# A change to a kernel

A Trainium2 kernel in Tile. Each change is traced through the code before it is run; then its result is given, and at the end why.

## The inputs

From the reference program:

~~~python
kernel_name = 'mk_adj_resnorm_d2_adj_512_7a4ee6'
def setup_inputs(seed: int = 0):
    np.random.seed(seed)
    _w = jnp.asarray
    def _rec_inputs():
        import jax
        import jax.numpy as jnp
        _gk = jax.random.key(seed)
        x = -0.0002928 + 1 * jax.random.normal(jax.random.fold_in(_gk, 1), (128, 128, 512), jnp.float32)
        _a = jax.random.bernoulli(jax.random.fold_in(_gk, 2), 0.125, (128, 128))
        _af = _a.astype(jnp.float32)
        adj = _af
        return x, adj
    x, adj = _rec_inputs()
    def _L0_gnn_setup():
        import jax, jax.numpy as jnp
        import numpy as np
        B, N, D, H = (4, 2048, 512, 8)
        HD = D // H
        key = jax.random.key(seed)
        ks = jax.random.split(key, 10)
        x = jax.random.normal(ks[0], (B, N, D), dtype=jnp.float32)
        adj = (jax.random.uniform(ks[1], (N, N)) < 0.1).astype(jnp.float32)
        s = 1.0 / np.sqrt(D)
        Wq = jax.random.normal(ks[2], (D, D), dtype=jnp.float32) * s
        Wk = jax.random.normal(ks[3], (D, D), dtype=jnp.float32) * s
        Wv = jax.random.normal(ks[4], (D, D), dtype=jnp.float32) * s
        Wo = jax.random.normal(ks[5], (D, D), dtype=jnp.float32) * s
        bq = jnp.zeros((D,), jnp.float32)
        bk = jnp.zeros((D,), jnp.float32)
        bv = jnp.zeros((D,), jnp.float32)
        bo = jnp.zeros((D,), jnp.float32)
        return {'x': x, 'adj': adj, 'Wq': Wq, 'bq': bq, 'Wk': Wk, 'bk': bk, 'Wv': Wv, 'bv': bv, 'Wo': Wo, 'bo': bo}
    _L0_gnn_all = _L0_gnn_setup()
    _L0_gnn_in = {k: v for k, v in _L0_gnn_all.items() if k in ('Wq', 'bq', 'Wk', 'bk', 'Wv', 'bv', 'Wo', 'bo', )}
    del _L0_gnn_all
    def _L1_gnn_setup():
        import jax, jax.numpy as jnp
        import numpy as np
        ALPHA = 0.2
        key = jax.random.key(seed)
        k0, k1, k2, k3 = jax.random.split(key, 4)
        B, N, C, F = (64, 1024, 512, 512)
        x = jax.random.normal(k0, (B, N, C), dtype=jnp.float32)
        W = jax.random.normal(k1, (C, F), dtype=jnp.float32) * (1.414 / np.sqrt(C + F))
        a = jax.random.normal(k2, (2 * F, 1), dtype=jnp.float32) * (1.414 / np.sqrt(2 * F + 1))
        beta = jnp.ones((1,), dtype=jnp.float32)
        mask = (jax.random.uniform(k3, (N, N)) < 0.3).astype(jnp.float32)
        return {'x': x, 'W': W, 'a': a, 'beta': beta, 'mask': mask}
    _L1_gnn_all = _L1_gnn_setup()
    _L1_gnn_in = {k: v for k, v in _L1_gnn_all.items() if k in ('W', 'a', 'beta', )}
    del _L1_gnn_all
    return {
        "x": x,
        "adj": adj,
        "L0_gnn_Wq": _L0_gnn_in["Wq"],
        "L0_gnn_bq": _L0_gnn_in["bq"],
        "L0_gnn_Wk": _L0_gnn_in["Wk"],
        "L0_gnn_bk": _L0_gnn_in["bk"],
        "L0_gnn_Wv": _L0_gnn_in["Wv"],
        "L0_gnn_bv": _L0_gnn_in["bv"],
        "L0_gnn_Wo": _L0_gnn_in["Wo"],
        "L0_gnn_bo": _L0_gnn_in["bo"],
        "L1_gnn_W": _L1_gnn_in["W"],
        "L1_gnn_a": _L1_gnn_in["a"],
        "L1_gnn_beta": _L1_gnn_in["beta"],
    }
~~~

## The kernel

This version passes the check below. Parts that the changes do not touch are left out, as marked.

~~~python
from contextlib import ExitStack
import concourse.bass as bass
import concourse.tile as tile
from concourse import mybir
from concourse.masks import make_identity
from concourse._compat import with_exitstack
F32 = mybir.dt.float32
AF = mybir.ActivationFunctionType
ALU = mybir.AluOpType
AX = mybir.AxisListType
P = 128
Q = 32
EPS = 1e-5
ALPHA = 0.2
NEG = 1000000000.0
STEP = 72.624
@with_exitstack
def gnn_two_layers(
    ctx: ExitStack,
    tc: tile.TileContext,
    x: bass.AP,
    adj: bass.AP,
    wq: bass.AP,
    bq: bass.AP,
    wk: bass.AP,
    bk: bass.AP,
    wv: bass.AP,
    bv: bass.AP,
    wo: bass.AP,
    bo: bass.AP,
    w1: bass.AP,
    a1: bass.AP,
    beta: bass.AP,
    out: bass.AP,
):
    nc = tc.nc
    B, N, D = x.shape
    H = 8
    HD = D // H
    NC = D // P
    HP = H // 2
    G = 2
    NG = B // G
    HF = D // 2
    SCALE = 1.0 / HD**0.5
    assert N == P and NC == 2 * G and HP == NC
    cpool = ctx.enter_context(tc.tile_pool(name="const", bufs=1))
    grp = ctx.enter_context(tc.tile_pool(name="grp", bufs=2))
    wk2 = ctx.enter_context(tc.tile_pool(name="wk2", bufs=2))
    st = ctx.enter_context(tc.tile_pool(name="st", bufs=6))
    ps_mm = ctx.enter_context(tc.tile_pool(name="ps_mm", bufs=8, space=bass.MemoryType.PSUM))
    scr = ctx.enter_context(tc.tile_pool(name="scr", bufs=4, space=bass.MemoryType.DRAM))
    def load_blocks(g):
        if g == 1:
            t = wk2.tile([P, H, N], F32, tag="attnT", name="xblk_1")
            t = t.rearrange("p (t b) d -> p t b d", t=G)
        else:
            t = grp.tile([P, G, 4, P], F32, tag="xb", name=f"xblk_{g}", bufs=1)
        for a in range(4):
            (nc.scalar if g < 2 and a >= 2 else nc.sync).dma_start(
                out=t[a * Q : (a + 1) * Q].rearrange("r t b d -> r (t b) d"),
                in_=x[g * G : (g + 1) * G, :, a * P : (a + 1) * P].rearrange(
                    "t (b r) d -> r (t b) d", r=Q
                ),
            )
        return t
    def load_x(b):
        t = wk2.tile([P, D], F32, tag="x", name=f"x_{b}", bufs=4)
        nc.sync.dma_start(out=t, in_=x[b])
        return t
    def turned(name):
        return cpool.tile([P, NC, D], F32, tag=name, name=name)
    def load_turned(t, src):
        nc.sync.dma_start(out=t, in_=src.rearrange("(p m) f -> p m f", m=NC))
    def broadcast(pool, src, n, name):
        t = pool.tile([P, n], F32, tag=name, name=f"{name}_in")
        nc.gpsimd.dma_start(out=t, in_=src.rearrange("(o n) -> o n", o=1).broadcast_to([P, n]))
        return t
    wv_sb, wq_sb, wk_sb = turned("wv_sb"), turned("wq_sb"), turned("wk_sb")
    xblk, xn = {0: load_blocks(0), 1: load_blocks(1)}, {}
    bias_rows = cpool.tile([3 * NC, P], F32, tag="bias_rows", name="bias_rows")
    for i, src in enumerate((bq, bk, bv)):
        nc.scalar.dma_start(
            out=bias_rows[i * NC : (i + 1) * NC], in_=src.rearrange("(c p) -> c p", p=P)
        )
    load_turned(wq_sb, wq)
    wo_sb = cpool.tile([P, NC, D], F32, tag="wo_sb", name="wo_sb")
    w1_sb = cpool.tile([P, NC, D], F32, tag="w1_sb", name="w1_sb")
    def load_weight(t, src):
        nc.sync.dma_start(out=t, in_=src.rearrange("(c p) f -> p c f", p=P))
    def load_again(t, src):
        nc.sync.dma_start(
            out=t[:, :2, :], in_=src[: 2 * P].rearrange("(c p) f -> p c f", p=P)
        )
    ident = cpool.tile([P, P], F32, tag="ident", name="ident")
    make_identity(nc, ident)
    def keep_busy(n, name):
        t = ps_mm.tile([P, P], F32, tag="mm", name=name)
        for _ in range(n):
            nc.tensor.matmul(t, ident, ident, start=True, stop=True)
        return t
    early = keep_busy(20, "early")
    nc.tensor.transpose(early[:, : 3 * NC], bias_rows, ident[: 3 * NC, : 3 * NC])
    bias_c = cpool.tile([P, 3 * NC], F32, tag="bias_c", name="bias_c")
    nc.scalar.copy(bias_c, early[:, : 3 * NC])
    mhalf = cpool.tile([P, G], F32, tag="mhalf", name="mhalf")
    nc.gpsimd.memset(mhalf, -0.5)
    bq_c, bk_c, bv_c = (bias_c[:, i * NC : (i + 1) * NC] for i in range(3))
    s2_in = [cpool.tile([P, Q], F32, tag=f"s2_in{k}", name=f"s2_in{k}") for k in range(2)]
    for t in s2_in:
        nc.gpsimd.memset(t, 0.0)
    adj_sb = cpool.tile([P, N], F32, tag="adj_sb", name="adj_sb")
    later = {}
    def load_later():
        nc.gpsimd.dma_start(out=adj_sb, in_=adj)
        later["beta"] = broadcast(cpool, beta, 1, "beta_b")
        later["bo"] = broadcast(cpool, bo, D, "bo_b")
        for j in range(2):
            a_j = a1[j * D : (j + 1) * D].rearrange("f o -> (f o)")
            later["a", j] = broadcast(wk2, a_j, D, "uf")
    amask = cpool.tile([P, N], F32, tag="amask", name="amask")
    def make_mask():
        nc.vector.tensor_scalar(amask, adj_sb, 1.0, NEG, ALU.subtract, ALU.mult)
    beta_i = cpool.tile([P, P], F32, tag="beta_i", name="beta_i")
    def make_beta():
        nc.vector.tensor_scalar(beta_i, ident, later["beta"], None, ALU.mult)
    wa_row = [cpool.tile([P, D], F32, tag=f"wa_row{j}", name=f"wa_row{j}") for j in range(2)]
    wa_col = cpool.tile([P, 2, NC], F32, tag="wa_col", name="wa_col")
    def wa_column(j, c):
        t = wk2.tile([P, D], F32, tag="u", name=f"wa_t_{j}_{c}", bufs=1)
        nc.vector.scalar_tensor_tensor(
            t, w1_sb[:, c, :], 1.0, later["a", j], ALU.mult, ALU.mult,
            accum_out=wa_col[:, j, c : c + 1],
        )
    wa_ps = {}
    def wa_turn(j):
        wa_ps[j] = ps_mm.tile([P, NC, P], F32, tag="mm", name=f"pwa_{j}")
        for c in range(NC):
            nc.tensor.transpose(
                wa_ps[j][:, c, :], wa_col[:, j, c : c + 1].broadcast_to([P, P]), ident
            )
    def wa_centre(j):
        mean = st.tile([P, 1], F32, tag="wm", name=f"wa_mean_{j}")
        row = wa_row[j]
        nc.vector.tensor_copy(row, wa_ps[j].rearrange("p c n -> p (c n)"))
        nc.vector.reduce_sum(mean, row, axis=AX.X)
        nc.vector.tensor_scalar(mean, mean, 1.0 / D, None, ALU.mult)
        nc.vector.tensor_scalar(row, row, mean, None, ALU.subtract)
    left = {}
    W_SB = {"q": wq_sb, "k": wk_sb, "v": wv_sb, "w": wo_sb, "h": w1_sb}
    sums = {}
    def load_k_and_v():
        nc.vector.memset(wk_sb[:, 0, :1], 0.0)
        load_turned(wk_sb, wk)
        load_turned(wv_sb, wv)
    def weight_sum(name, n, eng):
        w_sb = W_SB[name]
        a11, a21 = w_sb[:, :2, :HF], w_sb[:, :2, HF:]
        a12, a22 = w_sb[:, 2:, :HF], w_sb[:, 2:, HF:]
        if name not in sums:
            sums[name] = cpool.tile([P, 3, G, HF], F32, tag=f"s_{name}", name=f"s_{name}")
        s2, s3, s4 = (sums[name][:, i] for i in range(3))
        left[name] = {1: a11, 2: a12, 3: s4, 4: a22, 5: a21, 6: s2, 7: s3}
        if n == 3:
            eng.tensor_tensor(s3, a11, a21, ALU.subtract)
        elif n == 1:
            eng.tensor_tensor(a21, a21, a22, ALU.add)
        elif n == 2:
            eng.tensor_tensor(s2, a21, a11, ALU.subtract)
        else:
            eng.tensor_tensor(s4, a12, s2, ALU.subtract)
    tx, qT, kT, vb, y, hp, main, side, oT, zT, xr = ({} for _ in range(11))
    BIAS = {"q": bq_c, "k": bk_c}
    OUT = {"q": qT, "k": kT, "v": vb, "w": y, "h": hp}
    xT_all = cpool.tile([P, NC, G, 2, N], F32, tag="xT", name="xT")
    xs_all = cpool.tile([P, 4, 2, 2, N], F32, tag="tx", name="tx")
    def turn_x(g, t):
        nc.vector.transpose(
            xT_all[:, :, t, g % 2, :].rearrange("p m (b r) -> p b m r", r=Q),
            xblk[g][:, t].rearrange("p b (c m) -> p b m c", c=Q),
        )
    def x_blocks(slots):
        s = slice(slots, slots + 1) if isinstance(slots, int) else slice(0, 2)
        b = [xT_all[:, 2 * h : 2 * h + 2, j, s] for h in range(2) for j in range(G)]
        t = [xs_all[:, i, :, s] for i in range(4)]
        b11, b12, b21, b22, t1, t2, t3, t4 = (a.rearrange("p c s n -> p c (s n)") for a in b + t)
        return b11, b12, b21, b22, (t1, t2, t3, t4)
    def part(name, g, k):
        i = int(k[1]) - 1
        if name in "qkvx":
            b11, b12, b21, b22, t = x_blocks(None if name in "qk" else g % 2)
            return t[i] if k[0] == "t" else {"b11": b11, "b12": b12, "b21": b21, "b22": b22}[k]
        if k[0] == "b":
            src = (oT if name == "w" else zT)[g * G + int(k[2]) - 1]
            return src[:, 2 * i : 2 * i + 2]
        if (name, g) not in tx:
            tx[name, g] = grp.tile([P, 4, 2, N], F32, tag=f"t{name}", name=f"t{name}_{g}", bufs=1)
        return tx[name, g][:, i]
    def block_sum(name, g, n):
        to, a, b = {
            1: ("t1", "b12", "b11"), 2: ("t2", "b22", "t1"), 3: ("t3", "b22", "b12"),
            4: ("t4", "b21", "t2"),
        }[n]
        nc.gpsimd.tensor_tensor(part(name, g, to), part(name, g, a), part(name, g, b), ALU.subtract)
    def factor(name, g, n):
        return part(name, g, ("b11", "b21", "b22", "t4", "t1", "t2", "t3")[n - 1])
    two = {}
    def region(name, g, n):
        if n in (7, 4):
            return side[name, g]
        if name in "qk":
            return (two if n == 2 else main)[name, g]
        return main[name, g][:, 1 if n == 2 else 0]
    def product(name, g, n):
        first = n in (1, 7) or (n == 2 and name in "qk")
        if first:
            t = ps_mm.tile([P, 2, HF], F32, tag="mm", name=f"p{n}{name}_{g}")
            if n == 7:
                side[name, g] = t if name in "qk" else t[:, 0]
            else:
                (main if n == 1 else two)[name, g] = t
        out = region(name, g, n)
        if n in (1, 2) and name not in left:
            a = W_SB[name][:, 2 * (n - 1) : 2 * n, :HF]
        else:
            a = left[name][n]
        b = factor(name, g, n)
        if name in "vwh":
            for c in range(2):
                nc.tensor.matmul(
                    out, b[:, c, :], a[:, c, :], start=first and c == 0, stop=(c == 1),
                    skip_group_check=True,
                )
        else:
            for m in range(2):
                for c in range(2):
                    nc.tensor.matmul(
                        out[:, m, :], a[:, c, m * P : (m + 1) * P], b[:, c, :],
                        start=first and m == 0 and c == 0, stop=(c == 1),
                        skip_group_check=True,
                    )
    def block(name, g, i, j):
        out = OUT[name]
        if name in "qk":
            if g not in out:
                out[g] = grp.tile([P, NC, G, 2, N], F32, tag=name, name=f"{name}T_{g}", bufs=1)
            return out[g][:, 2 * i : 2 * i + 2, j].rearrange("p m s n -> p m (s n)")
        return whole(name, g * G + j)[:, i * HF : (i + 1) * HF]
    def whole(name, b):
        out = OUT[name]
        if b not in out:
            out[b] = wk2.tile(
                [P, D], F32, tag=name, name=f"{name}_{b}", bufs=4 if name == "v" else 2
            )
        return out[b]
    pl = {}
    def plain(name, b):
        pl[name, b] = ps_mm.tile([P, D], F32, tag="mm", name=f"pl{name}_{b}")
        src, again = (oT, wq_sb) if name == "w" else (zT, wk_sb)
        for c in range(NC):
            nc.tensor.matmul(
                pl[name, b], src[b][:, c, :], (again if c < 2 else W_SB[name])[:, c, :],
                start=(c == 0), stop=(c == NC - 1),
            )
    def plain_take(b):
        nc.vector.tensor_tensor(whole("w", b), pl["w", b], xr[b], ALU.add)
    def take_part(name, g, n, i, j):
        src, dst = region(name, g, n), block(name, g, i, j)
        if name in "vh":
            nc.scalar.copy(dst, src)
        elif name == "w":
            res = xr[g * G + j][:, i * HF : (i + 1) * HF]
            nc.vector.tensor_tensor(dst, src, res, ALU.add)
        else:
            for m in range(2):
                nc.scalar.activation(
                    dst[:, m, :], src[:, m, :], AF.Identity,
                    bias=BIAS[name][:, 2 * i + m : 2 * i + m + 1],
                )
    def add_block(name, g, n, i, j):
        src, dst = region(name, g, n), block(name, g, i, j)
        nc.vector.tensor_tensor(dst, src, dst, ALU.add)
    psc, s_t, nmax, rsum, rinv, sb, scr_t, ab = ({} for _ in range(8))
    def scores(b):
        g, i = divmod(b, G)
        psc[b] = [
            ps_mm.tile([P, HP, N], F32, tag="mm", name=f"psc_{b}_{j}") for j in range(2)
        ]
        qs, ks = (t[g - g % 2][:, :, i, g % 2, :] for t in (qT, kT))
        for m in range(HP):
            for j in range(2):
                feats = slice(j * HD, (j + 1) * HD)
                nc.tensor.matmul(
                    psc[b][j][:, m, :], qs[feats, m, :], ks[feats, m, :],
                    start=True, stop=True,
                )
    def mask(b, j):
        if b not in s_t:
            s_t[b] = wk2.tile([P, H, N], F32, tag="s", name=f"s_{b}")
        nc.vector.scalar_tensor_tensor(
            s_t[b][:, j * HP : (j + 1) * HP, :], psc[b][j], SCALE,
            amask.rearrange("p (o n) -> p o n", o=1).broadcast_to([P, HP, N]),
            ALU.mult, ALU.add,
        )
    def row_max(b):
        nmax[b] = st.tile([P, H], F32, tag="nmax", name=f"nmax_{b}")
        nc.vector.tensor_reduce(nmax[b], s_t[b], AX.X, ALU.max, negate=True)
    def exps(b, k):
        if b not in rsum:
            rsum[b] = st.tile([P, H], F32, tag="rsum", name=f"rsum_{b}")
        for h in range(2 * k, 2 * k + 2):
            nc.scalar.activation(
                s_t[b][:, h, :], s_t[b][:, h, :], AF.Exp, bias=nmax[b][:, h : h + 1],
                accum_out=rsum[b][:, h : h + 1],
            )
    def row_inv(b):
        rinv[b] = st.tile([P, H], F32, tag="rinv", name=f"rinv_{b}")
        nc.vector.reciprocal(rinv[b], rsum.pop(b))
    def normalise(b, k):
        if b not in sb:
            sb[b] = wk2.tile([P, 4, H, Q], F32, tag="sb", name=f"sb_{b}", bufs=1)
        for h in range(2 * k, 2 * k + 2):
            nc.scalar.mul(
                sb[b][:, :, h, :], s_t[b][:, h, :].rearrange("p (b c) -> p b c", c=Q),
                rinv[b][:, h : h + 1],
            )
    def attn_write(b):
        scr_t[b] = scr.tile([P, 4, H * Q], F32, tag="scr", name=f"scr_{b}")
        nc.sync.dma_start(out=scr_t[b], in_=sb.pop(b).rearrange("p b h c -> p b (h c)"))
    def attn_read(b):
        ab[b] = wk2.tile([P, 4, H * Q], F32, tag="ab", name=f"ab_{b}")
        for n in range(4):
            nc.sync.dma_start(
                out=ab[b][n * Q : (n + 1) * Q],
                in_=scr_t[b][:, n, :].rearrange("(a r) e -> r a e", r=Q),
            )
    def residual(b):
        xr[b] = xn.pop(b)
        nc.gpsimd.tensor_tensor(xr[b], xr[b], later["bo"], ALU.add)
    attnT, po, x1, stats, mv, ve, rstd, s12, s12n = ({} for _ in range(9))
    def turn_attn(b, half):
        if b not in attnT:
            attnT[b] = wk2.tile([P, H, N], F32, tag="attnT", name=f"attnT_{b}")
        rows = slice(2 * half, 2 * half + 2)
        nc.vector.transpose(
            attnT[b].rearrange("p h (a r) -> p a h r", r=Q)[:, rows],
            ab[b].rearrange("p a (h c) -> p a h c", c=Q)[:, rows],
        )
    def attend(b):
        po[b] = ps_mm.tile([P, NC, N], F32, tag="mm", name=f"po_{b}")
        for m in range(HP):
            for j in range(2):
                h = 2 * m + j
                nc.tensor.matmul(
                    po[b][j * HD : (j + 1) * HD, m, :],
                    vb[b][:, h * HD : (h + 1) * HD],
                    attnT[b][:, j * HP + m, :],
                    start=True, stop=True,
                )
    def attend_evict(b):
        oT[b] = wk2.tile([P, NC, N], F32, tag="oT", name=f"oT_{b}")
        src = po.pop(b)
        for c in range(NC):
            nc.scalar.activation(
                oT[b][:, c, :], src[:, c, :], AF.Identity, bias=bv_c[:, c : c + 1]
            )
    def bn_stats(src, b, name):
        stats[b] = st.tile([P, nc.vector.BN_STATS_DIM], F32, tag="stats", name=f"stats_{name}_{b}")
        nc.vector.bn_stats(stats[b], src[b])
    def bn_aggr(b, name):
        g, i = divmod(b, G)
        if (name, g) not in mv:
            mv[name, g] = st.tile(
                [P, G, nc.vector.BN_AGGR_DIM], F32, tag=f"mv{name}", name=f"mv_{name}_{g}"
            )
        nc.vector.bn_aggr(mv[name, g][:, i, :], stats.pop(b))
    def pair(d, key, tag, shape=(P, G)):
        if key not in d:
            d[key] = st.tile(list(shape), F32, tag=tag, name=f"{tag}_{key}".replace(" ", ""))
        return d[key]
    def part_of(i):
        return slice(0, G) if i is None else slice(i, i + 1)
    def add_eps(g, name, i=None):
        t, r = pair(ve, (name, g), f"ve{name}"), part_of(i)
        nc.vector.tensor_scalar(t[:, r], mv[name, g][:, r, 1], EPS, None, ALU.add)
    def inv_std(g, name, i=None):
        t, r = pair(rstd, (name, g), f"rstd{name}"), part_of(i)
        nc.gpsimd.tensor_tensor(t[:, r], ve[name, g][:, r], mhalf[:, r], ALU.pow)
    def row_product(b, j):
        g, i = divmod(b, G)
        if g not in s12:
            s12[g] = st.tile([P, G, 2], F32, tag="s12", name=f"s12_{g}")
        z = wk2.tile([P, D], F32, tag="u", name=f"ya_{b}_{j}", bufs=1)
        nc.vector.scalar_tensor_tensor(
            z, y[b], 1.0, wa_row[j], ALU.mult, ALU.mult, accum_out=s12[g][:, i, j : j + 1]
        )
    def scale_s(g, i=None):
        if g not in s12n:
            s12n[g] = s2_in[g % 2][:, : 2 * G].rearrange("p (j i) -> p i j", i=G)
        t, r = s12n[g], part_of(i)
        nc.vector.tensor_tensor(
            t[:, r], s12[g][:, r],
            rstd["c", g][:, r].rearrange("p (i o) -> p i o", o=1).broadcast_to([P, r.stop - r.start, 2]),
            ALU.mult,
        )
    def norm_c(b):
        g, i = divmod(b, G)
        x1[b] = wk2.tile([P, D], F32, tag="x1", name=f"x1_{b}", bufs=4)
        nc.gpsimd.tensor_scalar(
            x1[b], y[b], mv["c", g][:, i, 0:1], rstd["c", g][:, i : i + 1],
            ALU.subtract, ALU.mult,
        )
    pb, ev, ee, emax, esum, einv, att, pat, attT = ({} for _ in range(9))
    def spread_s2(g, one=None):
        r = part_of(one)
        t = ps_mm.tile([P, r.stop - r.start, N], F32, tag="mm", name=f"pb_{g}_{r.start}")
        for i in range(r.start, r.stop):
            pb[g, i] = t[:, i - r.start, :]
            nc.tensor.transpose(pb[g, i], s12n[g][:, i, 1:2].broadcast_to([P, P]), ident)
    s2x, s2_d, att_d, ab2 = {}, {}, {}, {}
    def s2_turn(g):
        s2x[g] = wk2.tile([P, Q], F32, tag="s2x", name=f"s2x_{g}")
        nc.vector.transpose(s2x[g], s2_in[g % 2])
    def s2_write(g):
        s2_d[g] = scr.tile([G, P], F32, tag="s2d", name=f"s2d_{g}")
        for i in range(G):
            nc.sync.dma_start(
                out=s2_d[g][i].rearrange("(a r) -> a r", r=Q),
                in_=s2x[g].rearrange("(a q) r -> a q r", q=Q)[:, G + i, :],
            )
    def s2_read(g):
        t = wk2.tile([P, G, N], F32, tag="pb", name=f"pb_{g}", bufs=1)
        nc.sync.dma_start(
            out=t.rearrange("p i n -> p (i n)"),
            in_=s2_d[g].rearrange("(o i) n -> o (i n)", o=1).broadcast_to([P, G * N]),
        )
        for i in range(G):
            pb[g, i] = t[:, i, :]
    def by_blocks(g):
        return g < NG - 2
    def weights_write(g):
        att_d[g] = scr.tile([P, 4, G * Q], F32, tag="attd", name=f"attd_{g}")
        nc.sync.dma_start(
            out=att_d[g].rearrange("p b e -> p (b e)"), in_=att[g].rearrange("p i n -> p (i n)")
        )
    def weights_read(g):
        ab2[g] = wk2.tile([P, 4, G * Q], F32, tag="ab2", name=f"ab2_{g}", bufs=1)
        for n in range(4):
            nc.sync.dma_start(
                out=ab2[g][n * Q : (n + 1) * Q],
                in_=att_d[g][:, n, :].rearrange("(a r) e -> r a e", r=Q),
            )
    def weights_turn(g):
        nc.vector.transpose(
            pair_rows(attT, g, "attT").rearrange("p i (a r) -> p a i r", r=Q),
            ab2[g].rearrange("p a (i c) -> p a i c", c=Q),
        )
    def pair_rows(d, g, tag):
        if g not in d:
            d[g] = wk2.tile([P, G, N], F32, tag=tag, name=f"{tag}_{g}", bufs=1)
        return d[g]
    def edge(g, i):
        nc.vector.scalar_tensor_tensor(
            pair_rows(ev, g, "ev")[:, i, :], pb[g, i], s12n[g][:, i, 0:1], adj_sb, ALU.add, ALU.mult
        )
    def leaky(g, i=None):
        t, v, r = pair_rows(ee, g, "ee"), ev[g], part_of(i)
        nc.vector.scalar_tensor_tensor(t[:, r], v[:, r], ALPHA, v[:, r], ALU.mult, ALU.max)
    def edge_max(g, i=None):
        t, r = pair(emax, g, "emax"), part_of(i)
        nc.vector.tensor_reduce(t[:, r], ee[g][:, r], AX.X, ALU.max, negate=True)
    def edge_exp(g, one=None):
        t, r = pair(esum, g, "esum"), part_of(one)
        for i in range(r.start, r.stop):
            nc.scalar.activation(
                ee[g][:, i, :], ee[g][:, i, :], AF.Exp, bias=emax[g][:, i : i + 1],
                accum_out=t[:, i : i + 1],
            )
    def edge_inv(g, i=None):
        t, r = pair(einv, g, "einv"), part_of(i)
        nc.vector.reciprocal(t[:, r], esum[g][:, r])
    def weights(g, i):
        out, src, more = pair_rows(att, g, "att")[:, i, :], ee[g][:, i, :], beta_i
        if by_blocks(g):
            out = att[g].rearrange("p i n -> p (i n)").rearrange("p (b i c) -> p i b c", i=G, c=Q)[:, i]
            src, more = (t.rearrange("p (b c) -> p b c", c=Q) for t in (src, more))
        nc.vector.scalar_tensor_tensor(out, src, einv[g][:, i : i + 1], more, ALU.mult, ALU.add)
    def turn_weights(g, one=None):
        r = part_of(one)
        pat[g, one] = ps_mm.tile([P, r.stop - r.start, N], F32, tag="mm", name=f"pat_{g}_{r.start}")
        for i in range(r.start, r.stop):
            nc.tensor.transpose(pat[g, one][:, i - r.start, :], att[g][:, i, :], ident)
    def weights_evict(g, one=None):
        nc.scalar.copy(pair_rows(attT, g, "attT")[:, part_of(one)], pat[g, one])
    pz, u, nmr = {}, {}, {}
    def aggregate(b):
        g, i = divmod(b, G)
        pz[b] = ps_mm.tile([P, NC, N], F32, tag="mm", name=f"pz_{b}")
        for c in range(NC):
            nc.tensor.matmul(
                pz[b][:, c, :], x1[b][:, c * P : (c + 1) * P], attT[g][:, i, :],
                start=True, stop=True,
            )
    def aggregate_evict(b):
        zT[b] = wk2.tile([P, NC, N], F32, tag="zT", name=f"zT_{b}")
        nc.scalar.copy(zT[b], pz.pop(b))
    def elu_exp(b):
        nc.scalar.activation(whole("h", b), pl.get(("h", b), hp.get(b)), AF.Exp)
    def elu_max(b):
        u[b] = wk2.tile([P, D], F32, tag="uf", name=f"u_{b}")
        nc.vector.scalar_tensor_tensor(
            u[b], pl.get(("h", b), hp.get(b)), 0.0, x1.pop(b), ALU.max, ALU.add
        )
    def elu_sum(b):
        nc.vector.scalar_tensor_tensor(u[b], hp.pop(b), 1.0, u[b], ALU.min, ALU.add)
    def half(i):
        return slice(i * HF, (i + 1) * HF)
    def end_product(b, i):
        pl["h", b, i] = ps_mm.tile([P, HF], F32, tag="mm", name=f"plh_{b}_{i}")
        for c in range(NC):
            nc.tensor.matmul(
                pl["h", b, i], zT[b][:, c, :], (wk_sb if c < 2 else w1_sb)[:, c, half(i)],
                start=(c == 0), stop=(c == NC - 1),
            )
    def end_exp(b, i):
        nc.scalar.activation(whole("h", b)[:, half(i)], pl["h", b, i], AF.Exp)
    def end_max(b, i):
        if b not in u:
            u[b] = wk2.tile([P, D], F32, tag="uf", name=f"u_{b}")
        nc.vector.scalar_tensor_tensor(
            u[b][:, half(i)], pl["h", b, i], 0.0, x1[b][:, half(i)], ALU.max, ALU.add
        )
    def end_sum(b, i):
        nc.vector.scalar_tensor_tensor(
            u[b][:, half(i)], hp[b][:, half(i)], 1.0, u[b][:, half(i)], ALU.min, ALU.add
        )
    def end_stats(b, i):
        if b not in stats:
            stats[b] = st.tile(
                [P, 2, nc.vector.BN_STATS_DIM], F32, tag="stats2", name=f"stats2_{b}"
            )
        nc.vector.bn_stats(stats[b][:, i, :], u[b][:, half(i)])
    def end_aggr(b):
        bn_aggr(b, "f")
    def end_norm(b, i):
        g, j = divmod(b, G)
        dst, scale, bias = u[b][:, half(i)], rstd["f", g][:, j : j + 1], nmr[g][:, j : j + 1]
        if i == 0:
            nc.scalar.activation(dst, dst, AF.Identity, bias=bias, scale=scale)
        else:
            nc.vector.tensor_scalar(dst, dst, scale, bias, ALU.mult, ALU.add)
    def end_store(b, i):
        if b == 2 * NG - 1:
            if i == 0:
                nc.sync.dma_start(out=out[b], in_=u[b])
            return
        (nc.scalar if i == 0 else nc.sync).dma_start(
            out=out[b][:, half(i)], in_=u[b][:, half(i)]
        )
    def shift(g, i=None):
        t, r = pair(nmr, g, "nmr"), part_of(i)
        nc.vector.scalar_tensor_tensor(
            t[:, r], mv["f", g][:, r, 0], -1.0, rstd["f", g][:, r], ALU.mult, ALU.mult
        )
    def norm_f(b):
        g, i = divmod(b, G)
        nc.scalar.activation(
            u[b], u[b], AF.Identity,
            bias=nmr[g][:, i : i + 1], scale=rstd["f", g][:, i : i + 1],
        )
    def store(b):
        nc.sync.dma_start(out=out[b], in_=u.pop(b))
    def fetch_blocks(g):
        if g not in xblk:
            xblk[g] = load_blocks(g)
    def fetch_x(b):
        xn[b] = load_x(b)
    pieces = []
    def at(place, fn, *args):
        pieces.append((place, len(pieces), fn, args))
    def rows(g):
        b0, b1 = g * G, g * G + 1
        if g % 2 == 0:
            return (
                (-63.18, fetch_blocks, g), (-56.066, turn_x, g, 0), (-50.12, turn_x, g, 1),
                (-32.921, block_sum, "x", g, 3), (-31.465, block_sum, "x", g, 1),
                (-28.542, product, "q", g, 1), (-28.403, take_part, "q", g, 1, 0, 0),
                (-26.676, product, "k", g, 1), (-26.003, product, "k", g, 2),
                (-24.525, product, "q", g, 7), (-23.847, product, "q", g, 2),
                (-22.29, take_part, "k", g, 1, 0, 0), (-22.016, add_block, "q", g, 2, 0, 0),
                (-20.3, block_sum, "x", g, 2), (-19.926, product, "q", g, 6),
                (-17.572, add_block, "k", g, 2, 0, 0), (-16.877, take_part, "q", g, 6, 1, 0),
                (-16.095, fetch_x, b1), (-13.558, product, "k", g, 6), (-12.431, product, "q", g, 5),
                (-11.287, take_part, "k", g, 6, 1, 0), (-11.187, take_part, "q", g, 5, 1, 1),
                (-10.474, product, "k", g, 7), (-9.901, fetch_x, b0), (-9.327, product, "k", g, 5),
# ... lines 596 to 650 left out
                (110.5, add_block, "h", g, 2, 0, 0), (113.251, take_part, "h", g, 3, 0, 1),
                (137.938, elu_max, b0), (138.06, elu_exp, b0), (138.262, elu_max, b1),
                (138.596, elu_exp, b1), (141.383, elu_sum, b0), (141.924, elu_sum, b1),
                (145.252, bn_stats, u, b0, "f"), (151.37, bn_aggr, b0, "f"),
# ... lines 655 to 659 left out
        return (
# ... lines 661 to 712 left out
            (163.394, add_block, "h", g, 4, 1, 0), (164.011, take_part, "h", g, 3, 0, 1),
            (164.095, add_block, "h", g, 2, 0, 0), (165.744, elu_max, b1),
            (166.694, elu_exp, b1), (167.428, elu_max, b0), (167.5, elu_sum, b1),
            (172.865, elu_exp, b0), (172.906, elu_sum, b0), (184.501, bn_stats, u, b1, "f"),
            (189.883, bn_aggr, b1, "f"), (194.753, bn_stats, u, b0, "f"),
# ... lines 718 to 721 left out
    def last_rows(g):
        b0, b1 = g * G, g * G + 1
        if g == NG - 2:
            return (
# ... lines 726 to 790 left out
                (80.577, add_block, "h", g, 7, 1, 1), (81.043, take_part, "h", g, 3, 0, 1),
                (81.137, product, "h", g, 4), (81.937, elu_max, b1),
                (82.727, add_block, "h", g, 4, 1, 0), (82.757, elu_exp, b1), (83.557, elu_max, b0),
                (84.177, elu_sum, b1), (84.497, elu_exp, b0), (84.927, bn_stats, u, b1, "f"),
                (85.547, elu_sum, b0), (86.297, bn_stats, u, b0, "f"), (86.917, bn_aggr, b0, "f"),
# ... lines 796 to 1043 left out
    def lay(g):
        own = rows(g) if g < NG - 2 else last_rows(g)
        places = other.get(g, [r[0] for r in own])
        for place, (_, fn, *args) in zip(places, own):
            at((g // 2) * STEP + place, fn, *args)
# ... lines 1049 to 1061 left out
    at(11.574, load_weight, wo_sb, wo)
    at(13.774, weight_sum, "v", 3, nc.gpsimd)
    at(15.054, weight_sum, "v", 1, nc.gpsimd)
    at(16.334, weight_sum, "v", 2, nc.gpsimd)
    at(17.614, weight_sum, "v", 4, nc.gpsimd)
    at(18.894, weight_sum, "w", 3, nc.gpsimd)
    at(19.764, make_mask)
    at(19.994, make_beta)
# ... lines 1070 to 1075 left out
    at(29.554, wa_column, 0, 1)
    at(30.284, weight_sum, "h", 3, nc.gpsimd)
    at(31.564, weight_sum, "w", 1, nc.gpsimd)
    at(32.844, weight_sum, "w", 2, nc.gpsimd)
    at(34.124, weight_sum, "w", 4, nc.gpsimd)
    at(34.928, wa_turn, 0)
    at(35.668, wa_centre, 0)
    at(41.348, wa_column, 1, 0)
    at(42.278, weight_sum, "h", 1, nc.gpsimd)
    at(42.868, wa_turn, 1)
    at(43.558, weight_sum, "h", 2, nc.gpsimd)
    at(44.838, weight_sum, "h", 4, nc.gpsimd)
    at(45.718, wa_centre, 1)
    at((NG // 2 - 1) * STEP + 1.661, load_again, wq_sb, wo)
    at((NG // 2 - 1) * STEP + -0.94, load_again, wk_sb, w1)
    with tc.manual_schedule():
        for _, _, fn, args in sorted(pieces, key=lambda p: p[:2]):
            fn(*args)
_INS = [
# ... lines 1095 to 1097 left out
_OUTS = [((128, 128, 512), "float32")]
def kernel(**inputs):
# ... lines 1100 to 1106 left out
    for name in _INS:
        a = _np.ascontiguousarray(inputs[name])
        arrays[f"in_{name}_dram"] = a
        args.append(nc.dram_tensor(f"in_{name}_dram", a.shape, _mybir.dt.from_np(a.dtype), kind="ExternalInput").ap())
    for i, (shape, dtype) in enumerate(_OUTS):
        dt = _mybir.dt.from_np(_np.dtype(dtype))
        args.append(nc.dram_tensor(f"out_{i}_dram", shape, dt, kind="ExternalOutput").ap())
# ... lines 1114 to 1119 left out
~~~

## The check

Each version is built for the chip and then run in the instruction-level simulator with its race detector on. The run must end, and the outputs must be finite and agree with the reference within bounds. A version can fail by a data race, a semaphore race, a deadlock, NaN or inf, wrong values, a read of memory that it has not written, or a refusal by the build. The simulator fills memory that was never written with NaN and refuses most reads of bytes that still belong to an earlier tile. Tile gives a tile its slot at its first write; tiles of one tag take their slots in the order in which the code first writes them, while other ready work may be reordered; a deadlock over slots is found when the kernel is built.

## Change 1, to the kernel above

~~~diff
--- before.py
+++ after.py
@@ -14,6 +14,7 @@
 ALPHA = 0.2
 NEG = 1000000000.0
 STEP = 72.624
+S_BUFS = 2
 @with_exitstack
 def gnn_two_layers(
     ctx: ExitStack,
@@ -65,7 +66,7 @@
             )
         return t
     def load_x(b):
-        t = wk2.tile([P, D], F32, tag="x", name=f"x_{b}", bufs=4)
+        t = wk2.tile([P, D], F32, tag="x", name=f"x_{b}", bufs=9)
         nc.sync.dma_start(out=t, in_=x[b])
         return t
     def turned(name):
@@ -105,6 +106,9 @@
     nc.scalar.copy(bias_c, early[:, : 3 * NC])
     mhalf = cpool.tile([P, G], F32, tag="mhalf", name="mhalf")
     nc.gpsimd.memset(mhalf, -0.5)
+    zero = cpool.tile([P, G], F32, tag="zero", name="zero")
+    nc.gpsimd.memset(zero, 0.0)
+    nc.vector.tensor_scalar(bias_c[:, :NC], bias_c[:, :NC], SCALE, None, ALU.mult)
     bq_c, bk_c, bv_c = (bias_c[:, i * NC : (i + 1) * NC] for i in range(3))
     s2_in = [cpool.tile([P, Q], F32, tag=f"s2_in{k}", name=f"s2_in{k}") for k in range(2)]
     for t in s2_in:
@@ -117,7 +121,7 @@
         later["bo"] = broadcast(cpool, bo, D, "bo_b")
         for j in range(2):
             a_j = a1[j * D : (j + 1) * D].rearrange("f o -> (f o)")
-            later["a", j] = broadcast(wk2, a_j, D, "uf")
+            later["a", j] = broadcast(wk2, a_j, D, "oT")
     amask = cpool.tile([P, N], F32, tag="amask", name="amask")
     def make_mask():
         nc.vector.tensor_scalar(amask, adj_sb, 1.0, NEG, ALU.subtract, ALU.mult)
@@ -248,6 +252,8 @@
         return whole(name, g * G + j)[:, i * HF : (i + 1) * HF]
     def whole(name, b):
         out = OUT[name]
+        if name == "w" and b not in out:
+            out[b] = xr.pop(b)
         if b not in out:
             out[b] = wk2.tile(
                 [P, D], F32, tag=name, name=f"{name}_{b}", bufs=4 if name == "v" else 2
@@ -263,24 +269,28 @@
                 start=(c == 0), stop=(c == NC - 1),
             )
     def plain_take(b):
-        nc.vector.tensor_tensor(whole("w", b), pl["w", b], xr[b], ALU.add)
+        t = whole("w", b)
+        nc.vector.tensor_tensor(t, pl["w", b], t, ALU.add)
     def take_part(name, g, n, i, j):
         src, dst = region(name, g, n), block(name, g, i, j)
         if name in "vh":
             nc.scalar.copy(dst, src)
         elif name == "w":
-            res = xr[g * G + j][:, i * HF : (i + 1) * HF]
-            nc.vector.tensor_tensor(dst, src, res, ALU.add)
+            nc.vector.tensor_tensor(dst, src, dst, ALU.add)
         else:
             for m in range(2):
                 nc.scalar.activation(
                     dst[:, m, :], src[:, m, :], AF.Identity,
                     bias=BIAS[name][:, 2 * i + m : 2 * i + m + 1],
+                    scale=SCALE if name == "q" else 1.0,
                 )
     def add_block(name, g, n, i, j):
         src, dst = region(name, g, n), block(name, g, i, j)
-        nc.vector.tensor_tensor(dst, src, dst, ALU.add)
-    psc, s_t, nmax, rsum, rinv, sb, scr_t, ab = ({} for _ in range(8))
+        if name == "q":
+            nc.vector.scalar_tensor_tensor(dst, src, SCALE, dst, ALU.mult, ALU.add)
+        else:
+            nc.vector.tensor_tensor(dst, src, dst, ALU.add)
+    psc, s_t, nmax, rsum, rinv, scr_t, ab = ({} for _ in range(7))
     def scores(b):
         g, i = divmod(b, G)
         psc[b] = [
@@ -296,37 +306,35 @@
                 )
     def mask(b, j):
         if b not in s_t:
-            s_t[b] = wk2.tile([P, H, N], F32, tag="s", name=f"s_{b}")
-        nc.vector.scalar_tensor_tensor(
-            s_t[b][:, j * HP : (j + 1) * HP, :], psc[b][j], SCALE,
-            amask.rearrange("p (o n) -> p o n", o=1).broadcast_to([P, HP, N]),
-            ALU.mult, ALU.add,
+            s_t[b] = wk2.tile([P, 4, H, Q], F32, tag="s", name=f"s_{b}", bufs=S_BUFS)
+        nc.vector.tensor_tensor(
+            s_t[b][:, :, j * HP : (j + 1) * HP, :].rearrange("p b h c -> p h b c"),
+            psc[b][j].rearrange("p h (b c) -> p h b c", c=Q),
+            amask.rearrange("p (o b c) -> p o b c", o=1, c=Q).broadcast_to([P, HP, 4, Q]),
+            ALU.add,
         )
     def row_max(b):
         nmax[b] = st.tile([P, H], F32, tag="nmax", name=f"nmax_{b}")
-        nc.vector.tensor_reduce(nmax[b], s_t[b], AX.X, ALU.max, negate=True)
+        nc.vector.tensor_reduce(
+            nmax[b], s_t[b].rearrange("p b h c -> p h b c"), AX.XY, ALU.max, negate=True
+        )
     def exps(b, k):
         if b not in rsum:
             rsum[b] = st.tile([P, H], F32, tag="rsum", name=f"rsum_{b}")
         for h in range(2 * k, 2 * k + 2):
             nc.scalar.activation(
-                s_t[b][:, h, :], s_t[b][:, h, :], AF.Exp, bias=nmax[b][:, h : h + 1],
+                s_t[b][:, :, h, :], s_t[b][:, :, h, :], AF.Exp, bias=nmax[b][:, h : h + 1],
                 accum_out=rsum[b][:, h : h + 1],
             )
     def row_inv(b):
         rinv[b] = st.tile([P, H], F32, tag="rinv", name=f"rinv_{b}")
         nc.vector.reciprocal(rinv[b], rsum.pop(b))
     def normalise(b, k):
-        if b not in sb:
-            sb[b] = wk2.tile([P, 4, H, Q], F32, tag="sb", name=f"sb_{b}", bufs=1)
         for h in range(2 * k, 2 * k + 2):
-            nc.scalar.mul(
-                sb[b][:, :, h, :], s_t[b][:, h, :].rearrange("p (b c) -> p b c", c=Q),
-                rinv[b][:, h : h + 1],
-            )
+            nc.scalar.mul(s_t[b][:, :, h, :], s_t[b][:, :, h, :], rinv[b][:, h : h + 1])
     def attn_write(b):
         scr_t[b] = scr.tile([P, 4, H * Q], F32, tag="scr", name=f"scr_{b}")
-        nc.sync.dma_start(out=scr_t[b], in_=sb.pop(b).rearrange("p b h c -> p b (h c)"))
+        nc.sync.dma_start(out=scr_t[b], in_=s_t.pop(b).rearrange("p b h c -> p b (h c)"))
     def attn_read(b):
         ab[b] = wk2.tile([P, 4, H * Q], F32, tag="ab", name=f"ab_{b}")
         for n in range(4):
@@ -337,7 +345,7 @@
     def residual(b):
         xr[b] = xn.pop(b)
         nc.gpsimd.tensor_tensor(xr[b], xr[b], later["bo"], ALU.add)
-    attnT, po, x1, stats, mv, ve, rstd, s12, s12n = ({} for _ in range(9))
+    attnT, po, x1, stats, mv, ve, rstd, s12, s12n, nmc = ({} for _ in range(10))
     def turn_attn(b, half):
         if b not in attnT:
             attnT[b] = wk2.tile([P, H, N], F32, tag="attnT", name=f"attnT_{b}")
@@ -386,6 +394,10 @@
     def inv_std(g, name, i=None):
         t, r = pair(rstd, (name, g), f"rstd{name}"), part_of(i)
         nc.gpsimd.tensor_tensor(t[:, r], ve[name, g][:, r], mhalf[:, r], ALU.pow)
+        if name == "c":
+            m = pair(nmc, g, "nmc")[:, r]
+            nc.gpsimd.tensor_tensor(m, mv["c", g][:, r, 0], t[:, r], ALU.mult)
+            nc.gpsimd.tensor_tensor(m, zero[:, r], m, ALU.subtract)
     def row_product(b, j):
         g, i = divmod(b, G)
         if g not in s12:
@@ -405,10 +417,9 @@
         )
     def norm_c(b):
         g, i = divmod(b, G)
-        x1[b] = wk2.tile([P, D], F32, tag="x1", name=f"x1_{b}", bufs=4)
-        nc.gpsimd.tensor_scalar(
-            x1[b], y[b], mv["c", g][:, i, 0:1], rstd["c", g][:, i : i + 1],
-            ALU.subtract, ALU.mult,
+        x1[b] = y.pop(b)
+        nc.scalar.activation(
+            x1[b], x1[b], AF.Identity, bias=nmc[g][:, i : i + 1], scale=rstd["c", g][:, i : i + 1]
         )
     pb, ev, ee, emax, esum, einv, att, pat, attT = ({} for _ in range(9))
     def spread_s2(g, one=None):
@@ -492,7 +503,7 @@
             nc.tensor.transpose(pat[g, one][:, i - r.start, :], att[g][:, i, :], ident)
     def weights_evict(g, one=None):
         nc.scalar.copy(pair_rows(attT, g, "attT")[:, part_of(one)], pat[g, one])
-    pz, u, nmr = {}, {}, {}
+    pz, u, nmr, eh = {}, {}, {}, {}
     def aggregate(b):
         g, i = divmod(b, G)
         pz[b] = ps_mm.tile([P, NC, N], F32, tag="mm", name=f"pz_{b}")
@@ -504,15 +515,15 @@
     def aggregate_evict(b):
         zT[b] = wk2.tile([P, NC, N], F32, tag="zT", name=f"zT_{b}")
         nc.scalar.copy(zT[b], pz.pop(b))
+    def elu_max(b):
+        u[b] = x1.pop(b)
+        nc.vector.scalar_tensor_tensor(u[b], hp[b], 0.0, u[b], ALU.max, ALU.add)
     def elu_exp(b):
-        nc.scalar.activation(whole("h", b), pl.get(("h", b), hp.get(b)), AF.Exp)
-    def elu_max(b):
-        u[b] = wk2.tile([P, D], F32, tag="uf", name=f"u_{b}")
-        nc.vector.scalar_tensor_tensor(
-            u[b], pl.get(("h", b), hp.get(b)), 0.0, x1.pop(b), ALU.max, ALU.add
-        )
+        eh[b] = hp.pop(b)
+        nc.scalar.activation(eh[b], eh[b], AF.Relu, scale=-1.0)
+        nc.scalar.activation(eh[b], eh[b], AF.Exp, scale=-1.0)
     def elu_sum(b):
-        nc.vector.scalar_tensor_tensor(u[b], hp.pop(b), 1.0, u[b], ALU.min, ALU.add)
+        nc.gpsimd.tensor_tensor(u[b], u[b], eh.pop(b), ALU.add)
     def half(i):
         return slice(i * HF, (i + 1) * HF)
     def end_product(b, i):
@@ -525,10 +536,9 @@
     def end_exp(b, i):
         nc.scalar.activation(whole("h", b)[:, half(i)], pl["h", b, i], AF.Exp)
     def end_max(b, i):
-        if b not in u:
-            u[b] = wk2.tile([P, D], F32, tag="uf", name=f"u_{b}")
+        u[b] = x1[b]
         nc.vector.scalar_tensor_tensor(
-            u[b][:, half(i)], pl["h", b, i], 0.0, x1[b][:, half(i)], ALU.max, ALU.add
+            u[b][:, half(i)], pl["h", b, i], 0.0, u[b][:, half(i)], ALU.max, ALU.add
         )
     def end_sum(b, i):
         nc.vector.scalar_tensor_tensor(
~~~

### Trace

1. The hunks, in order.
 - `S_BUFS = 2` sizes tag "s".
 - `load_x`: tag "x" goes from 4 to 9 slots.
 - New const tile `zero`. The q columns of `bias_c` are scaled in place.
 - `later["a", j]` moves from tag "uf" to tag "oT" (2 slots).
 - `whole("w", b)` takes the `xr` tile. `plain_take` and `take_part` add in place.
 - SCALE moves from `mask` into `take_part` and `add_block` for q.
 - `mask`, `row_max`, `exps`, `normalise` and `attn_write` use one `[P, 4, H, Q]` tile. Tag "sb" goes.
 - `inv_std` also makes `nmc`. `norm_c` runs on ScalarE in the y tile. Tags "w" and "x1" go.
 - `elu_max`, `elu_exp`, `elu_sum` and `end_max` work in place. Tag "uf" goes.

2. Is `bias_c` scaled at the right time? `nc.scalar.copy(bias_c, ...)` writes all 12 columns, then VectorE rewrites columns 0 to 3, before any `take_part`. Tile orders the two by the tile's accesses. q becomes SCALE·src + SCALE·bq, and later blocks add SCALE·src. The score is then SCALE·(q·k), and `mask` adds only `amask`. The algebra is unchanged.

3. Shapes in `mask`: the output is `[P, HP, 4, Q]` with steps Q, H·Q and 1. The PSUM input is split into the same sizes, and `amask` is broadcast over HP. There is one PSUM input and one SBUF input, which is legal for VectorE. `row_max` reduces the b and c dims of `p h b c`, leaving `[P, H]`. `exps` and `normalise` address `[:, :, h, :]`, 4 by 32 elements, in place. `attn_write` sends p, b, (h c), the layout that "sb" had. Values are sound.

4. Does the "s" tile live too long? It now lasts until the `attn_write` DMA has read it, instead of until `normalise`. The rows that place `mask(b+2)` against `attn_write(b)` are left out, so this stays open.

5. `nmc`: `inv_std` computes mean·rstd, then 0 minus that, on GpSimd with SBUF operands only. `zero` is memset at the start. `norm_c` gives rstd·y − mean·rstd, the same value as before. Consecutive Pool instructions work on the same partitions, so the Trainium skill's GPSIMD page, which warns about reads across cores, does not bite here.

6. ELU: `Relu(-h)` and then `Exp(-t)` give exp(min(h, 0)), equal to min(exp(h), 1). The max part is taken from `hp[b]` first. Printed orders: 137.938 max then 138.06 exp (even b0), 165.744 then 166.694 (odd b1), 167.428 then 172.865 (odd b0), and 81.937 then 82.757 (group NG−2). In each, max precedes exp, so `hp.pop` comes after the read. The `other` places are not printed. `elu_sum` on GpSimd reads SBUF only. `end_max` reuses `x1[b]` for both halves without popping it, so the second half finds it.

7. `norm_c` pops y, so `row_product`, which reads `y[b]`, must be laid earlier. Those rows are left out, and no finding is drawn.

8. "oT": the two broadcast rows of `a1` hold both slots until `wa_column(1, ...)`, with uses at 41.348 and before `wa_turn` at 42.868. `attend_evict` of the first batches then needs these slots. Its place is left out, so a block of ScalarE behind VectorE is possible but not shown.

9. Tag "x": how long is one tile held now? The chain is `xn` → `xr` → `y.pop` → `x1` → `u`, and the last reader is `store`, `nc.sync.dma_start(out=out[b], in_=u.pop(b))`. Before the change the x slot ended at the w sum, and y, x1 and u had 2, 4 and 2 slots of their own, 12 in all with x. Nine slots now serve the whole chain.

10. Count at a middle trip, step 0 being an even group k with no override. Four tiles are fetched per STEP of 72.624.
 - Even group: b1 is fetched at −16.095 and b0 at −9.901. It is still read by `elu_sum` at 141.383 and 141.924, and by `bn_stats` of b0 at 145.252. `bn_aggr` of b0 is at 151.37, so b0's store lies after 151.37. b1's statistics are not among the entries printed up to 151.37, so in this sorted listing its store is later too.
 - Even group of the next step: fetched at 56.529 and 62.723, stored past 224.
 - Even group of the step after: fetched at 129.153 and 135.347.
 - Odd group of step 0: its `elu_max` of b0 is at 167.428 and its `bn_stats` at 194.753, so both tiles are held at 151.
 - Odd group of the next step: fetched at t + 72.624, where t is the odd fetch place.

11. The places of odd `fetch_x` are left out. For t below 78.7 both odd tiles of the next step are fetched before 151.37. The held tiles are then 2 + 2 + 2 + 2 + 2 = 10, against 9 slots. The even group fetches far ahead of its w sum, and the old 4 slots needed that sum done by about 56.5. The odd h rows (164.095) run about 53 after the even ones (110.5), so an odd fetch around 40 fits and one past 78.7 would be unusual. Odd tiles of step −1, with `bn_stats` at about 122, can only add to the count.

12. What happens at the tenth fetch? It is a DMA on `nc.sync`, and its write must wait until one of nine tiles is released. Each release needs that tile's `store`, which is also on `nc.sync` and is laid after the fetch: 135.347 or earlier against later than 151.37 for the typical t. The pieces are emitted in place order under `tc.manual_schedule()`. A sync queue stopped at the fetch never reaches the store, so fetch waits for store and store waits behind fetch. Rows that need `attn_write` and `attn_read` from sync stop as well.

13. Could the builder move the stores forward? Tags are first written in code order while other ready work may be reordered, but the block is named a manual schedule, which points to the written order being kept. That is the main uncertainty, with the unseen odd fetch place.

14. Space: x gains 5 × 2 KiB. "sb" frees 4 KiB, "w" 4, "x1" 8 and "uf" 4. The total falls, so no refusal over SBUF follows.

15. Weighing: the arithmetic and engine choices hold, and Tile orders the in-place reuse. The strongest fault is tag "x", where ten or more tiles are held with nine slots and the releasing stores sit behind the waiting fetch on one queue. The "oT" and "s" reuses come second and would end the same way. The forecast is a deadlock over slots, found at the build.

Verdict before the run: it deadlocks (chance of passing: 27 in 100).

### Result

The version deadlocked.

~~~text
DeadlockException: Deadlock detected!
Tile x_8_1308 (needed by I-1309, InstDMACopy from kernel.py::70) is waiting for a slot of tag 'x' of pool 'wk2' (bufs=9); all of that tag's slots are held by x_0_170, x_1_188, x_2_240, x_3_231, x_4_701, x_5_695, x_6_1015, x_7_1017, x_9_1258.
If the tiles on a line above must be live at the same time, raise bufs= for their tag or give some of them another tag.
  line 1124, in kernel: with _tile.TileContext(nc) as tc:
~~~

## Trying a fix

Step 12 found it, from step 9's chain. `x_8_1308` needs a tenth slot of tag `x` (bufs=9); `x_0` to `x_7` and `x_9` hold all nine. Batch 0's releasing `store` lies after 151.37, its fetch at 135.347. Only more slots keep the in-place chain.

~~~diff
--- before.py
+++ after.py
@@ -67,5 +67,5 @@
         return t
     def load_x(b):
-        t = wk2.tile([P, D], F32, tag="x", name=f"x_{b}", bufs=9)
+        t = wk2.tile([P, D], F32, tag="x", name=f"x_{b}", bufs=12)
         nc.sync.dma_start(out=t, in_=x[b])
         return t
~~~

Ten slots admit `x_8`. The fetches at 201.777 and 207.971 likely meet groups 1 to 5 still held, since group 1 has `bn_stats` at 194.753; that makes twelve tiles. Three more slots add 6 KiB, against 10 KiB net freed by the change, so space should hold. The risk is a left-out odd fetch or store place that needs a thirteenth slot, or a later fault in tag `s` or `oT`. Passing is likely. Chance of passing: 80 in 100.

The patched version passed the check.

The pass confirms that twelve slots suffice for the build and the check; the patched version was not run on a chip. It cures the fault and gives up 6 KiB per partition, with all of the change kept. Whether ten or eleven would do was not tried, and the count of twelve leans on left-out places. "Only more slots keep the in-place chain" is false: later `fetch_x` places or earlier stores could keep it too. The 135.347 in the try is the place of batch 8's fetch, not of batch 0's, whose place in the same rows is −9.901. Batch 0's `store` row and the `other` places, which can override printed ones, are left out, so the order of fetch and store is read from the printed rows and from the message's list of held tiles.

## Why change 1 failed

The deciding rule is in the check and in the message: a tile's first write needs a free slot of its tag. A slot frees only after the tile's last access, here the read by its `store`. If under `tc.manual_schedule()` all of the tag's slots are held and each holder's last access is laid behind the waiting write on the same queue, the build finds a deadlock. Before the change the w sum ended the x tile's use, and y, x1 and u had slots of their own.

On a chip. The build stops while the instructions are being ordered, so no program exists and nothing reaches a chip.

The trace in hindsight. Steps 9 to 12 decided it, and they hold. One clause is false: step 8 says that both broadcast rows of `a1` hold their slots until `wa_column(1, ...)`. Row 0 is read only by `wa_column(0, c)`, whose results `wa_turn` of 0 reads at 34.928, so its slot can be freed earlier. The verdict did not rest on that clause.

Step 11 guessed at the odd fetch place, which is left out. The message settles what the count needed, since the tiles of group 3 hold slots before the tenth fetch. Step 13's doubt is settled too: no store was moved forward in time to free a slot.

Steps 4, 7 and 8 stood on left-out rows. The patched version keeps the "s" and "oT" reuse and the pop in `norm_c`, and it passes, so none of them was a fault for this check.

To carry over. When a change lets one tile carry several formerly separate tags in place, count the tiles first written before the first final reader releases one. Compare that with `bufs`, and check whether the releasing reader, here a store, sits or waits behind the next first write, here a fetch, in the written order.
